# A change to a kernel

A Trainium2 kernel in raw Bass. Each change is traced through the code before it is run; then its result is given, and at the end why.

## The inputs

From the reference program:

~~~python
kernel_name = 'mk_perceiver_d1_seqx_r4_1b7396'
~~~

The reference program's inputs, by name, type and shape:

~~~text
x: float32 [4, 256, 256]
ctx_1024: float32 [4, 4096, 256]
mask_BxS2_bk0: bool [4, 4096]
L0_xattn_g1: float32 [256]
L0_xattn_b1: float32 [256]
L0_xattn_g2: float32 [256]
L0_xattn_b2: float32 [256]
L0_xattn_Wq: float32 [256, 1024]
L0_xattn_Wkv: float32 [256, 2048]
L0_xattn_Wout: float32 [1024, 256]
L0_attn_Qw: float32 [256, 256]
L0_attn_Kw: float32 [256, 256]
L0_attn_Vw: float32 [256, 256]
L0_ffn_wqkv: float32 [2, 256, 1536]
L0_ffn_q_scale: float32 [2, 64]
L0_ffn_k_scale: float32 [2, 64]
L0_ffn_wo: float32 [2, 512, 256]
L0_ffn_ln_g: float32 [2, 256]
L0_ffn_ln_b: float32 [2, 256]
L0_ffn_w1: float32 [2, 256, 1364]
L0_ffn_b1: float32 [2, 1364]
L0_ffn_w2: float32 [2, 682, 256]
L0_ffn_b2: float32 [2, 256]
~~~

## The kernel

This version passes the check below. Parts that the changes do not touch are left out, as marked.

~~~python
from contextlib import ExitStack
import numpy as np
import concourse.bass as bass
from concourse import mybir
F32 = mybir.dt.float32
F32R = mybir.dt.float32r
I32 = mybir.dt.int32
U8 = mybir.dt.uint8
ALU = mybir.AluOpType
ACT = mybir.ActivationFunctionType
X_AXIS = mybir.AxisListType.X
P = 128
BIG = 3.0e38
# ... lines 14 to 17 left out
H, DH = 16, 64
# ... lines 19 to 23 left out
NG = H // 2
GU = 2 * QT
TILES = B * QT
ITEMS = 1 + NCH
PLAN = 2 * ITEMS + 2
# ... lines 29 to 39 left out
def prepare_stage(nc, t, sems, args):
# ... lines 41 to 48 left out
    with nc.Block() as block:
# ... lines 50 to 69 left out
        def _(act):
            act.wait_ge(s["x_var"], 1)
            act.activation(t.x_std[:], t.x_mv[:, :, 1], ACT.Sqrt, bias=t.eps[:]).then_inc(s["x_std"], 1)
            for loaded, raw, (hi, lo) in weights:
                act.wait_ge(s[loaded], 16)
                act.activation(hi[:], raw[:], ACT.Copy).then_inc(s["hi_done"], 1)
# ... lines 76 to 80 left out
        def _(dve):
            dve.memset(t.mask8[:], 1)
# ... lines 83 to 93 left out
            then(dve.tensor_tensor_scan(upto, t.ones[0:B, :], flags, 0.0, ALU.mult, ALU.add))
            then(dve.tensor_scalar(place, flags, -1001.0, 1000.0, ALU.mult, ALU.add))
            then(dve.tensor_tensor(place, place, upto, ALU.add))
# ... lines 97 to 99 left out
            then(dve.tensor_tensor(hits, hits, t.first_key[:].unsqueeze(1).broadcast_to([B, NCH, NCH]), ALU.mult))
            then(dve.tensor_reduce(t.plan_rows[:, 0:NCH], hits, X_AXIS, ALU.add))
# ... lines 102 to 104 left out
            then(dve.tensor_scalar(slots, slots, t.next_slot[:], None, ALU.mult))
            then(dve.tensor_scalar(t.plan_rows[:, 2 * ITEMS:PLAN - 1], upto[:, NCH - 1:NCH], 1.0, None, ALU.add))
# ... lines 107 to 116 left out
            for k in range(TILES):
                dve.tensor_scalar(t.raw[:, 1 + k // QT, k % QT, :], t.x[:, k, :], t.x_mv[:, k, 0:1], t.x_rstd[:, k:k + 1],
                                  ALU.subtract, ALU.mult)
            dve.wait_ge(s["plan_moved"], 16)
            flat = t.plan_flat[:].rearrange("p (b c) -> p b c", b=B)
            for b in range(1, B):
                then(dve.tensor_tensor(flat[:, b, PLAN - 1:PLAN], flat[:, b - 1, PLAN - 1:PLAN],
                                       flat[:, b - 1, PLAN - 2:PLAN - 1], ALU.add))
            dve.tensor_copy(t.plan[:], t.plan_flat[:]).then_inc(s["plan_done"], 1)
            low_parts(dve, 0)
            low_parts(dve, 2)
            dve.wait_ge(s["params_loaded"], 64)
# ... lines 129 to 134 stand in the diff
        "stats_done", "var", "std", "rstd_done", "z_ready", "z_turned", "wide", "x_hi", "x_ready",
        "k_done", "k_hi", "k_ready", "v_done", "v_act", "v_dve",
        "s_done", "s_read", "bias_ready", "alpha_ready", "p_ready", "t_done", "pt_act", "pt_dve",
        "pv_done", "rescaled", "o_added", "dve_step", "pool_step",
        "o_norm", "o_turned", "ot_hi", "ot_lo", "out_done", "x_added")
    s = {n: sems(n) for n in names}
    tokens = args["ctx_1024"].rearrange("b n d -> (b n) d")
    mask_row = args["mask_BxS2_bk0"].rearrange("b (o n) -> o (b n)", o=1)
    wk = [w[:, :, 0:H * DH] for w in t.wkv]
    wv = [w[:, :, H * DH:2 * H * DH] for w in t.wkv]
    q_banks = [t.turn[0], t.turn[1], t.proj]
    k_banks = [t.proj[:], t.s_ps[0][:, 0:2, :].rearrange("p u n -> p (u n)"), t.turn[0][:], t.turn[1][:]]
    v_banks = [t.proj, t.turn[0], t.turn[1], t.proj]
    def counts(eng, b):
        n = eng.value_load(t.plan[0:1, bass.ds(b * PLAN + 2 * ITEMS, 1)], min_val=1, max_val=ITEMS)
        before = eng.value_load(t.plan[0:1, bass.ds(b * PLAN + 2 * ITEMS + 1, 1)], min_val=0, max_val=(B - 1) * ITEMS)
        return n, before
    def value_part(u):
        return t.v[:, u % 2, (u // 2) * 512:(u // 2 + 1) * 512]
    with nc.Block() as block:
        @block.sync
        def _(sp):
            with sp.Fori(0, B) as b:
                count, before = counts(sp, b)
                with sp.Fori(0, count) as i:
                    n = before + i
                    first_key = sp.value_load(t.plan[0:1, bass.ds(b * PLAN + i, 1)], min_val=0, max_val=B * CTX - CH)
                    sp.wait_ge(s["z_ready"], n + 1)
                    sp.dma_start(t.raw[:, 0, :, :], tokens[bass.ds(first_key, CH), :].rearrange("(t p) d -> p t d", p=P)).then_inc(s["raw_loaded"], 16)
                    sp.wait_ge(s["pen_used"], n + 1)
                    sp.dma_start(t.mask8[:, 0, :], mask_row[:, bass.ds(first_key, CH)].partition_broadcast(P)).then_inc(s["pen_loaded"], 16)
        @block.tensor
        def _(pe):
            def queries(b):
                pe.wait_ge(s["x_added"], 2 * b + 2)
                for u in range(4):
                    if u == 3:
                        pe.wait_ge(s["q_ready"], 4 * b + 1)
# ... lines 173 to 179 left out
            def turn_tokens(m):
                pe.wait_ge(s["z_ready"], m + 1)
                for kc in range(KC):
                    for kt in range(KT):
                        last = pe.transpose(t.proj[:, (kc * KT + kt) * P:(kc * KT + kt + 1) * P],
                                            t.z[:, kt, kc * P:(kc + 1) * P], t.ident[:])
                last.then_inc(s["z_turned"], 1)
            def project_keys(m, u):
                if u == 0:
                    pe.wait_ge(s["x_ready"], m + 1)
                if u == 1:
                    pe.wait_ge(s["s_read"], 8 * m + 1)
                for half in range(2):
                    mt = 2 * u + half
                    for kc in range(KC):
                        last = split_product(pe, k_banks[u][:, half * CH:(half + 1) * CH],
                                             [w[:, kc, mt * P:(mt + 1) * P] for w in wk],
                                             [x[:, kc, :] for x in t.xt], kc == 0, kc == KC - 1)
                last.then_inc(s["k_done"], 1)
            def project_values(n, u):
                if u == 0:
                    pe.wait_ge(s["k_ready"], 4 * n + 1)
                if u == 1 or u == 2:
                    pe.wait_ge(s["k_ready"], 4 * n + u + 2)
                if u == 3:
                    pe.wait_ge(s["v_act"], 2 * n + 1)
                for kc in range(KC):
                    last = split_product(pe, v_banks[u][:], [x[:, kc, u % 2 * P:(u % 2 + 1) * P] for x in t.xt],
                                         [w[:, kc, (u // 2) * 512:(u // 2 + 1) * 512] for w in wv], kc == 0, kc == KC - 1)
                last.then_inc(s["v_done"], 1)
            def scores(b, n, g):
                if g == 0:
                    pe.wait_ge(s["k_ready"], 4 * n + 2)
                    pe.wait_ge(s["q_ready"], 4 * b + 1)
# ... lines 214 to 221 left out
            def turn_probs(n, g):
                pe.wait_ge(s["p_ready"], 8 * n + g + 1)
                if g == 0:
                    pe.wait_ge(s["v_act"], 2 * n + 2)
                    pe.wait_ge(s["v_dve"], 2 * n + 1)
# ... lines 227 to 229 left out
                for u in range(GU):
                    for kt in range(KT):
                        last = pe.transpose(t.turn[u // 2][:, ((u % 2) * KT + kt) * P:((u % 2) * KT + kt + 1) * P],
                                            t.probs[g % 3][:, u, kt * P:(kt + 1) * P], t.ident[:])
                last.then_inc(s["t_done"], 1)
            def weighted_values(n, g):
                pe.wait_ge(s["pt_act"], 8 * n + g + 1)
                pe.wait_ge(s["pt_dve"], 8 * n + g + 1)
                pe.wait_ge(s["o_added"], 8 * n + g + NG)
# ... lines 239 to 244 left out
            def output_projection(b):
                pe.wait_ge(s["o_norm"], b + 1)
                for u in range(4):
                    if u >= 2:
                        pe.wait_ge(s["ot_lo"], 4 * b + u - 1)
                    for k in range(2):
                        for qt in range(QT):
                            last = pe.transpose(t.turn[u % 2][:, k * L + qt * P:k * L + (qt + 1) * P],
                                                t.onorm[:, qt, (2 * u + k) * P:(2 * u + k + 1) * P], t.ident[:])
                    last.then_inc(s["o_turned"], 1)
                pe.wait_ge(s["ot_lo"], 4 * b + 4)
                for qt in range(QT):
                    for k in range(8):
# ... lines 258 to 263 stand in the diff
            with pe.Fori(0, B) as b:
                count, before = counts(pe, b)
                pe.wait_ge(s["k_ready"], 4 * before + 1)
                queries(b)
# ... lines 268 to 293 stand in the diff
            def deviations(m):
                act.wait_ge(s["var"], m + 1)
                act.activation(t.std[:], t.mv[:, :, 1], ACT.Sqrt, bias=t.eps[:]).then_inc(s["std"], 1)
            def tokens_hi(m):
                act.wait_ge(s["wide"], m + 1)
                act.activation(t.xt[0][:].rearrange("p k n -> p (k n)"), t.wide[:].rearrange("p k n -> p (k n)"), ACT.Copy
                               ).then_inc(s["x_hi"], 1)
            def keys_hi(m, u):
                act.wait_ge(s["k_done"], 4 * m + u + 1)
                pair = k_banks[u].rearrange("p (m n) -> p m n", m=2)
                heads = t.kp[0:DH, 4 * u:4 * u + 4, :].rearrange("p (m o) n -> p m o n", o=2)
                act.activation(heads[:, :, 0, :], pair[0:DH], ACT.Copy)
                act.activation(heads[:, :, 1, :], pair[DH:P], ACT.Copy).then_inc(s["k_hi"], 1)
            def softmax_part(n, g):
                act.wait_ge(s["bias_ready"], 8 * n + g + 1)
                act.wait_ge(s["rescaled"], 8 * n + g + 1)
                act.activation(t.alpha[:, GU * g:GU * (g + 1)], t.mdiff[:, GU * g:GU * (g + 1)], ACT.Exp,
                               scale=0.125).then_inc(s["alpha_ready"], 1)
                for u in range(GU):
                    at = GU * g + u
                    last = act.activation(t.probs[g % 3][:, u, :], t.s_sb[g % 2][:, u, :], ACT.Exp,
                                          bias=t.mbias[:, at:at + 1], scale=0.125, accum_out=t.rowsum[:, at:at + 1])
                last.then_inc(s["p_ready"], 1)
            def store_turned(n, g):
                act.wait_ge(s["t_done"], 8 * n + g + 1)
                if g >= 3:
# ... lines 320 to 325 stand in the diff
                keys_hi(0, u)
            with act.Fori(0, B) as b:
                count, before = counts(act, b)
                for u in range(4):
                    act.wait_ge(s["q_done"], 4 * b + u + 1)
                    pair = q_banks[u % 3][:].rearrange("p (m n) -> p m n", m=2)
                    for o in range(2):
                        for half in (slice(0, DH), slice(DH, P)):
                            last = act.activation(t.qh[half, 4 * u + o:4 * u + 4:2, :], pair[o * DH:(o + 1) * DH], ACT.Copy)
# ... lines 335 to 360 stand in the diff
                                   ).then_inc(s["ot_hi"], 1)
        @block.gpsimd
        def _(pool):
            with pool.Fori(0, B) as b:
                count, before = counts(pool, b)
                with pool.Fori(0, count) as i:
                    n = pool.snap(before + i)
                    for g in range(NG):
                        cols = slice(GU * g, GU * (g + 1))
                        if g == 0:
                            pool.wait_ge(s["state_zero"], b + 1)
                        pool.wait_ge(s["alpha_ready"], 8 * n + g + 1)
                        pool.wait_ge(s["o_added"], 8 * n + g + 1)
                        pool.tensor_tensor(t.o[:, cols, :], t.o[:, cols, :],
                                           t.alpha[:, cols].unsqueeze(2).broadcast_to([P, GU, DH]), ALU.mult)
                        pool.tensor_tensor(t.den[:, cols], t.den[:, cols], t.alpha[:, cols], ALU.mult).then_inc(s["pool_step"], 1)
                        pool.wait_ge(s["pool_step"], 8 * n + g + 1)
                        pool.wait_ge(s["p_ready"], 8 * n + g + 1)
                        pool.tensor_tensor(t.den[:, cols], t.den[:, cols], t.rowsum[:, cols], ALU.add).then_inc(s["rescaled"], 1)
        @block.vector
        def _(dve):
            dve.memset(t.tick[:], 0.0).then_inc(s["s_read"], 2)
            dve.memset(t.pen[:], 0.0).then_inc(s["o_added"], NG)
            dve.memset(t.mbias[:], 0.0).then_inc(s["rescaled"], NG)
            dve.memset(t.mdiff[:], 0.0).then_inc(s["pen_used"], 1)
            dve.memset(t.mnew[:], 0.0).then_inc(s["x_added"], 2)
            def slot_of(buffer, slot):
                return buffer[:, bass.ds(slot, 1)].rearrange("p o k n -> p (o k) n")
            def statistics(m, slot):
                for k in range(KT):
                    last = dve.bn_stats(t.stats[:, k, :], slot_of(t.raw, slot)[:, k, :])
                last.then_inc(s["stats_done"], 1)
            def variances(m):
                dve.wait_ge(s["stats_done"], m + 1)
                dve.memset(t.tick[:, 1:2], 0.0)
                for k in range(KT):
                    last = dve.bn_aggr(t.mv[:, k, :], t.stats[:, k, :])
                last.then_inc(s["var"], 1)
            def inverse_deviations(m):
                dve.wait_ge(s["std"], m + 1)
                dve.reciprocal(t.rstd[:], t.std[:]).then_inc(s["rstd_done"], 1)
            def normalised(m, slot):
                dve.wait_ge(s["rstd_done"], m + 1)
                for k in range(KT):
                    last = dve.tensor_scalar(t.z[:, k, :], slot_of(t.raw, slot)[:, k, :], t.mv[:, k, 0:1], t.rstd[:, k:k + 1],
                                             ALU.subtract, ALU.mult)
                last.then_inc(s["z_ready"], 1)
            def gained(m, slot):
                dve.wait_ge(s["z_turned"], m + 1)
                gain = t.gains[:, bass.ds(slot, 1), :].rearrange("p o n -> p (o n)")
                for kc in range(KC):
                    last = dve.tensor_scalar(t.wide[:, kc, :], t.proj[:, kc * CH:(kc + 1) * CH], gain[:, kc:kc + 1],
                                             gain[:, KC + kc:KC + kc + 1], ALU.mult, ALU.add)
                last.then_inc(s["wide"], 1)
            def tokens_lo(m):
                dve.wait_ge(s["x_hi"], m + 1)
                dve.tensor_tensor(t.xt[1][:], t.wide[:], t.xt[0][:].bitcast(F32), ALU.subtract).then_inc(s["x_ready"], 1)
            def keys_lo(m, u):
                dve.wait_ge(s["k_hi"], 4 * m + u + 1)
                pair = k_banks[u].rearrange("p (m n) -> p m n", m=2)
                hi = t.kp[0:DH, 4 * u:4 * u + 4, :].rearrange("p (m o) n -> p m o n", o=2).bitcast(F32)
# ... lines 422 to 427 stand in the diff
            normalised(0, 1)
            gained(0, 1)
            tokens_lo(0)
            for u in range(2):
                keys_lo(0, u)
            with dve.Fori(0, B) as b:
                count, before = counts(dve, b)
                dve.memset(t.mstate[:], -BIG)
                dve.memset(t.den[:], 0.0)
                dve.memset(t.o[:], 0.0).then_inc(s["state_zero"], 1)
                for u in range(4):
                    dve.wait_ge(s["q_hi"], 4 * b + u + 1)
                    pair = q_banks[u % 3][:].rearrange("p (m n) -> p m n", m=2)
                    for o in range(2):
                        for half in (slice(0, DH), slice(DH, P)):
                            last = dve.tensor_tensor(t.ql[half, 4 * u + o:4 * u + 4:2, :], pair[o * DH:(o + 1) * DH],
                                                     t.qh[half, 4 * u + o:4 * u + 4:2, :].bitcast(F32), ALU.subtract)
                    last.then_inc(s["q_ready"], 1)
                with dve.Fori(0, count) as i:
                    n = dve.snap(before + i)
                    slot = dve.value_load(t.plan[0:1, bass.ds(b * PLAN + ITEMS + i, 1)], min_val=0, max_val=B)
                    for g in range(NG + 5):
                        if g >= 5:
                            cols = slice(GU * (g - 5), GU * (g - 4))
# ... lines 452 to 463 stand in the diff
                            if g >= 2:
                                dve.wait_ge(s["p_ready"], 8 * n + g - 1)
                            dve.memset(t.tick[:, 0:1], 0.0)
                            for u in range(GU):
                                at = GU * g + u
                                last = dve.tensor_tensor_reduce(
                                    out=t.s_sb[g % 2][:, u, :], in0=t.s_ps[g % 2][:, u, :], in1=t.pen[:], scale=1.0,
                                    scalar=t.mstate[:, at:at + 1], op0=ALU.add, op1=ALU.max, accum_out=t.mnew[:, at:at + 1])
                            last.then_inc(s["s_read"], 1)
                            dve.wait_ge(s["s_read"], 8 * n + g + 3)
                            dve.tensor_tensor(t.mdiff[:, cols], t.mstate[:, cols], t.mnew[:, cols], ALU.subtract)
# ... lines 475 to 507 stand in the diff
                dve.wait_ge(s["dve_step"], b + 1)
                dve.tensor_tensor(t.onorm[:].rearrange("p q (h d) -> p h q d", h=H),
                                  t.o[:].rearrange("p (h q) d -> p h q d", q=QT),
                                  t.inv[:].rearrange("p (h q) -> p h q", q=QT).unsqueeze(3).broadcast_to([P, H, QT, DH]),
                                  ALU.mult).then_inc(s["o_norm"], 1)
                for u in range(4):
                    dve.wait_ge(s["ot_hi"], 4 * b + u + 1)
                    out, hi = (o[:, 2 * u:2 * u + 2, :].rearrange("p k n -> p (k n)") for o in (t.ot[1], t.ot[0]))
                    dve.tensor_tensor(out, t.turn[u % 2][:], hi.bitcast(F32), ALU.subtract).then_inc(s["ot_lo"], 1)
                for qt in range(QT):
                    dve.wait_ge(s["out_done"], 2 * b + qt + 1)
                    x = t.x[:, bass.ds(b * QT + qt, 1), :].rearrange("p o n -> p (o n)")
                    dve.tensor_tensor(x, x, t.s_ps[qt][:, 0, :], ALU.add).then_inc(s["x_added"], 1)
def split_blocks(w, k, cols):
    return [part[:, k, cols] for part in w]
def attend_stage(nc, t, sems, args):
    s = {n: sems(n) for n in (
        "w_loaded", "w_hi", "w_ready", "mask_loaded", "step", "var", "std", "z_ready", "turned", "xt_hi", "xt_ready",
        "qk_done", "qk_hi", "qk_ready", "v_done", "v_act", "v_dve", "s_done", "s_read", "bias_ready", "p_ready",
        "t_done", "pt_ready", "pv_done", "x_done")}
    with nc.Block() as block:
# ... lines 529 to 534 left out
        def _(pe):
# ... lines 536 to 552 left out
            for pair in range(4):
# ... lines 554 to 559 left out
                last.then_inc(s["v_done"], 1)
# ... lines 561 to 568 left out
            for b in range(B):
                pe.wait_ge(s["p_ready"], b + 1)
                pe.wait_ge(s["v_act"], 2)
                pe.wait_ge(s["v_dve"], 2)
# ... lines 573 to 582 left out
        def _(act):
            act.wait_ge(s["var"], 1)
            act.activation(t.std[:], t.mv[:, :, 1], ACT.Sqrt, bias=t.eps[:]).then_inc(s["std"], 1)
            for k in range(3):
                act.wait_ge(s["w_loaded"], 48)
                act.activation(t.w[k][0][:], t.w_raw[k][:], ACT.Copy).then_inc(s["w_hi"], 1)
            for a in range(4):
                half, kc = a // 2, a % 2
                act.wait_ge(s["turned"], a + 1)
                act.activation(t.xt[0][:, kc, half * 512:half * 512 + 512], t.bank[a][:], ACT.Copy).then_inc(s["xt_hi"], 1)
            for c in range(8):
                half, which, mt = c // 4, c % 4 // 2, c % 2
                act.wait_ge(s["qk_done"], c + 1)
                act.activation((t.qt, t.kt)[which][0][:, mt, half * 512:half * 512 + 512], t.bank[(4 + c) % 8][:], ACT.Copy
                               ).then_inc(s["qk_hi"], 1)
            for pair in (0, 2):
                act.wait_ge(s["v_done"], pair + 1)
                act.activation(t.v[:, 2 * pair:2 * pair + 2, :].rearrange("p k n -> p (k n)"), t.bank[4 + pair][:], ACT.Copy
                               ).then_inc(s["v_act"], 1)
# ... lines 602 to 609 left out
        def _(dve):
# ... lines 611 to 615 left out
            for k in range(TILES):
                last = dve.bn_stats(t.stats[:, k, :], t.x[:, k, :])
            then(last)
            for k in range(TILES):
                last = dve.bn_aggr(t.mv[:, k, :], t.stats[:, k, :])
            last.then_inc(s["var"], 1)
            dve.wait_ge(s["std"], 1)
            then(dve.reciprocal(t.rstd[:], t.std[:]))
            for k in range(TILES):
                dve.tensor_scalar(t.z[:, k, :], t.x[:, k, :], t.mv[:, k, 0:1], t.rstd[:, k:k + 1], ALU.subtract, ALU.mult
# ... lines 626 to 639 left out
            for pair in (1, 3):
                dve.wait_ge(s["v_done"], pair + 1)
                dve.tensor_copy(t.v[:, 2 * pair:2 * pair + 2, :].rearrange("p k n -> p (k n)"), t.bank[4 + pair][:]
                                ).then_inc(s["v_dve"], 1)
            dve.wait_ge(s["mask_loaded"], 16)
            for b in range(B):
                dve.wait_ge(s["s_done"], b + 1)
                for qt in range(QT):
                    at = 2 * b + qt
                    last = dve.tensor_tensor_reduce(
                        out=t.s_sb[:, at, :], in0=t.bank[b][:, qt * L:(qt + 1) * L], in1=t.causal[:, qt, :], scale=1.0,
                        scalar=-BIG, op0=ALU.add, op1=ALU.max, accum_out=t.mx[:, at:at + 1])
                then(last)
                dve.tensor_scalar(t.bias[:, 2 * b:2 * b + 2], t.mx[:, 2 * b:2 * b + 2], -1.0 / 16.0, None, ALU.mult
# ... lines 654 to 658 left out
            for b in range(B):
                dve.wait_ge(s["pv_done"], b + 1)
                for qt in range(QT):
                    at = 2 * b + qt
                    last = dve.scalar_tensor_tensor(out=t.x[:, at, :], in0=t.bank[b][:, qt * D:(qt + 1) * D],
                                                    scalar=t.inv[:, at:at + 1], in1=t.x[:, at, :], op0=ALU.mult, op1=ALU.add)
# ... lines 665 to 681 left out
def transformer_stage(nc, t, sems, args, out):
    names = (
# ... lines 684 to 687 left out
        "o_turned", "o_hi", "o_ready", "e_done", "e_added", "half_stats", "stats_shifted", "var", "std", "mv_ready",
# ... lines 689 to 697 left out
    with nc.Block() as block:
        @block.sync
        def _(sp):
# ... lines 701 to 706 left out
            with sp.Fori(0, DEPTH) as l:
                def layer(name):
                    return args[f"L0_ffn_{name}"][bass.ds(l, 1)]
# ... lines 710 to 730 left out
                stats = t.stats[:].rearrange("p (b q) n -> p b q n", q=2)
                load(t.stats[1:P, :, 6:12], t.tail_stats[0:P - 1, :, :], "stats_shifted")
                load(stats[0:1, :, 1, 6:12], tails[P - 1:P, :, 0, :], "stats_shifted")
# ... lines 734 to 751 left out
        def _(pool):
            pool.memset(t.tick[:], 0.0)
# ... lines 754 to 758 left out
            def split(parts, raw, loads, base):
                hi, lo = parts
                pool.wait_ge(s["stage_loaded"], loads)
                pool.tensor_tensor(t.tick[:, 1:2], t.tick[:, 0:1], t.tick[:, 0:1], ALU.add)
# ... lines 763 to 770 left out
            with pool.Fori(0, DEPTH) as l:
                def cosines(i):
# ... lines 773 to 775 left out
                    for w in range(2):
                        last = pool.tensor_tensor(
                            t.cos_part[:, w, :, :], t.qk_sb[i % 2][:, w, :].rearrange("p (h d) -> p h d", h=LH),
                            t.cos[:, i % 2, w, :].unsqueeze(1).broadcast_to([P, LH, LDH]), ALU.mult)
# ... lines 780 to 782 left out
                for q in range(QT):
                    pool.tensor_tensor(t.cos[:, q], t.rot_cos[:, q], t.scales[:], ALU.mult)
                    for a, b in ((0, 32), (32, 0)):
                        last = pool.tensor_tensor(t.sin[:, q, :, a:a + 32], t.rot_sin[:, q, :, a:a + 32],
                                                  t.scales[:, :, b:b + 32], ALU.mult)
# ... lines 788 to 799 left out
                pool.tensor_tensor(t.y[:], t.y[:], t.b2[:].unsqueeze(1).broadcast_to([P, TILES, D]), ALU.add).then_inc(s["b2_added"], 1)
# ... lines 801 to 923 left out
        def _(act):
            act.wait_ge(s["first_var"], 1)
            act.activation(t.std[:], t.mv[:, :, 1], ACT.Sqrt, bias=t.eps[:]).then_inc(s["first_std"], 1)
            act.wait_ge(s["stage_loaded"], 16)
            act.activation(t.wqkv[0][:].rearrange("p k n -> p (k n)"), t.staging[:], ACT.Copy).then_inc(s["first_hi"], 1)
            with act.Fori(0, DEPTH) as l:
                def store_tile(i, w):
# ... lines 931 to 936 left out
                    act.activation(dst, t.bank[w][:], ACT.Copy).then_inc(s["qkv_copied"], 1)
# ... lines 938 to 946 left out
                def store_heads(i):
                    q = slice((i % 2) * P, (i % 2 + 1) * P)
                    for c in range(3):
                        act.wait_ge(s["c_done"], 24 * l + 3 * i + c + 1)
                        bank = t.bank[3 + c][:].rearrange("p (k n) -> p k n", k=4)
                        if c < 2:
                            act.activation(t.qh[:, 4 * c:4 * c + 4, q], bank, ACT.Copy).then_inc(s["c_hi"], 1)
                        else:
                            act.activation(t.kp[0:LDH, 0:LH:2, q], bank[0:LDH], ACT.Copy)
                            act.activation(t.kp[0:LDH, 1:LH:2, q], bank[LDH:P], ACT.Copy).then_inc(s["c_hi"], 1)
                def attend(b, j):
                    n = 32 * l + 8 * b
                    if j < LH + 2:
# ... lines 960 to 966 left out
                        if j >= 2 and j % 2:
# ... lines 968 to 971 left out
                            act.activation(t.pt[h % 2][:].rearrange("p k q -> p (k q)"), t.bank[3][:, 0:3 * P], ACT.Copy
                                           ).then_inc(s["pt_act"], 1)
                def store_output(b):
                    for q in range(QT):
                        act.wait_ge(s["o_turned"], 8 * l + 2 * b + q + 1)
                        act.activation(t.ot[0][:, q, :, :].rearrange("p k n -> p (k n)"), t.bank[(6, 3)[q]][:], ACT.Copy).then_inc(s["o_hi"], 1)
                for a in range(4):
                    half, kc = a // 2, a % 2
                    act.wait_ge(s["turned"], 8 * l + a + 1)
                    act.activation(t.xt[0][:, kc, 2 * half:2 * half + 2, kc:kc + L], halves(t.bank[a]), ACT.Copy).then_inc(s["xt_hi"], 1)
                for step in ACT_ORDER:
                    {"B": store_tile, "N": find_norms, "C": store_heads, "D": attend, "E": store_output}[step[0]](*step[1:])
                act.wait_ge(s["var"], l + 1)
                act.activation(t.std[:], t.mv[:, :, 1], ACT.Sqrt, bias=t.eps[:]).then_inc(s["std"], 1)
                for a in range(4):
                    half, kc = a // 2, a % 2
                    act.wait_ge(s["wide_ready"], 4 * l + a + 1)
                    act.activation(t.xt[0][:, kc, 2 * half:2 * half + 2, 0:L + kc], t.wide[:, kc, 2 * half:2 * half + 2, 0:L + kc],
                                   ACT.Copy).then_inc(s["xt_hi"], 1)
# ... lines 991 to 996 left out
                def hidden_hi(k):
# ... lines 998 to 1000 left out
                    act.activation(t.u[0][:, k % 6, :], t.hidden[k % 2][:], ACT.Copy).then_inc(s["u_hi"], 1)
# ... lines 1002 to 1007 left out
        def _(dve):
# ... lines 1009 to 1015 left out
            at_first(dve.memset(t.stats[:], 0.0))
            for k in (6, 9):
                last = dve.memset(t.stats[0:1, 0:TILES:2, k:k + 1], 64.0)
# ... lines 1019 to 1026 left out
            at_first(dve.reciprocal(t.rstd[:], t.std[:]))
            for k in range(TILES):
                dve.tensor_scalar(t.y[:, k, :], t.x[:, k, :], t.mv[:, k, 0:1], t.rstd[:, k:k + 1], ALU.subtract, ALU.mult
# ... lines 1030 to 1033 left out
            with dve.Fori(0, DEPTH) as l:
# ... lines 1035 to 1041 left out
                def rotate_tile(i, part):
                    if part == 3:
                        sine_part(i)
                    elif part == 4:
                        add_parts(i)
                def sine_part(i):
# ... lines 1048 to 1053 left out
                    for a, b in ((0, 32), (32, 0)):
                        for w in range(2):
                            last = dve.tensor_tensor(t.sin_part[:, w, :, a:a + 32], qk[:, w, :, b:b + 32],
                                                     t.sin[:, i % 2, w, a:a + 32].unsqueeze(1).broadcast_to([P, LH, 32]), ALU.mult)
                    last.then_inc(s["sin_part"], 1)
                def add_parts(i):
                    dve.wait_ge(s["sin_part"], 8 * l + i + 1)
                    dve.wait_ge(s["squared"], 8 * l + i + 1)
                    dve.tensor_reduce(t.sums[:, i % 2], t.squares[:].rearrange("p w (h d) -> p (w h) d", h=LH), X_AXIS, ALU.add
# ... lines 1063 to 1067 left out
                    dve.tensor_tensor(t.rot_q[i % 2][:], t.cos_part[:, 0].unsqueeze(2).broadcast_to([P, LH, 2, LDH]),
                                      t.sin_part[:, 0].unsqueeze(2).broadcast_to([P, LH, 2, LDH]), ALU.add)
                    k_view = t.rot_k[i % 2][:].rearrange("p (h d) -> p h d", h=LH)
                    dve.tensor_tensor(k_view, t.cos_part[:, 1], t.sin_part[:, 1], ALU.add).then_inc(s["summed"], 1)
                def divide_norms(i):
# ... lines 1073 to 1077 left out
                    dve.tensor_scalar(t.q_norm[:, i, :], t.inverses[:, 0:LH], 8.0, None, ALU.mult)
                    dve.tensor_tensor(k_view, k_view, t.inverses[:, LH:2 * LH].unsqueeze(2).broadcast_to([P, LH, LDH]), ALU.mult
# ... lines 1080 to 1092 left out
                def normalise(b, half):
# ... lines 1094 to 1096 left out
                    for q in range(QT):
                        last = dve.tensor_tensor(t.o[:, q, half * L:(half + 1) * L].rearrange("p (h d) -> p h d", h=4), o[:, q],
                                                 t.inv[:, :, q].unsqueeze(2).broadcast_to([P, 4, LDH]), ALU.mult)
                    last.then_inc(s["o_half"], 1)
                def attend(b, j):
                    n = 32 * l + 8 * b
                    if j < LH + 2:
                        if j == 7:
                            normalise(b, 0)
                        if j < LH:
# ... lines 1107 to 1110 left out
                            for q, cols, _ in keys_of(j):
                                last = dve.tensor_tensor_reduce(
                                    out=t.p[j % 4][:, cols], in0=t.bank[4 + j % 2][:, cols], in1=t.window[:, cols], scale=1.0,
                                    scalar=-BIG, op0=ALU.add, op1=ALU.max, accum_out=t.mx[:, j, q:q + 1])
                            last.then_inc(s["s_read"], 1)
                            dve.wait_ge(s["s_read"], n + j + 1)
                            dve.scalar_tensor_tensor(out=t.bias[:, j, :], in0=t.mx[:, j, :], scalar=-1.0,
                                                     in1=t.q_norm[:, 2 * b:2 * b + 2, j], op0=ALU.mult, op1=ALU.mult
# ... lines 1119 to 1128 left out
                def store_output(b):
# ... lines 1130 to 1133 left out
                    for q in range(QT):
                        dve.wait_ge(s["e_done"], 8 * l + 2 * b + q + 1)
                        dve.tensor_tensor(t.y[:, 2 * b + q, :], t.y[:, 2 * b + q, :], t.bank[7 - q][:, 0:D], ALU.add
                                          ).then_inc(s["e_added"], 1)
                    dve.wait_ge(s["e_added"], 8 * l + 2 * b + 2)
                    for k in (2 * b, 2 * b + 1):
                        dve.bn_stats(t.stats[:, k, 0:6], t.y[:, k, 0:P])
# ... lines 1141 to 1155 left out
                for k in range(TILES):
                    last = dve.bn_aggr(t.mv[:, k, :], t.stats[:, k, :])
                last.then_inc(s["var"], 1)
                dve.wait_ge(s["std"], l + 1)
                dve.reciprocal(t.mv[:, :, 1], t.std[:]).then_inc(s["mv_ready"], 1)
                dve.wait_ge(s["mv_ready"], l + 1)
                dve.scalar_tensor_tensor(out=t.edge[:], in0=t.mv[0:1, 0:TILES:2, 0], scalar=-1.0, in1=t.mv[0:1, 0:TILES:2, 1],
                                         op0=ALU.mult, op1=ALU.mult).then_inc(s["edge_row"], 1)
                for k in range(TILES):
                    dve.tensor_scalar(t.z[:, k, 0:P], t.y[:, k, 0:P], t.mv[:, k, 0:1], t.mv[:, k, 1:2], ALU.subtract, ALU.mult)
                dve.wait_ge(s["mv_shifted"], 32 * l + 32)
                for k in range(TILES):
                    last = dve.tensor_scalar(t.z[:, k, P:D], t.y[:, k, P:D], t.mv_up[:, k, 0:1], t.mv_up[:, k, 1:2], ALU.subtract, ALU.mult)
# ... lines 1169 to 1171 left out
                dve.tensor_scalar(t.wide[:, 1, :, 0], t.bank[4][:, 0:B], t.ln[:, 0, 1:2], t.ln[:, 1, 1:2], ALU.mult, ALU.add)
                for a in range(4):
                    half, kc = a // 2, a % 2
                    dve.wait_ge(s["turned"], 8 * l + 4 + a + 1)
                    dve.tensor_scalar(t.wide[:, kc, 2 * half:2 * half + 2, kc:kc + L], halves(t.bank[a]), t.ln[:, 0, kc:kc + 1],
                                      t.ln[:, 1, kc:kc + 1], ALU.mult, ALU.add).then_inc(s["wide_ready"], 1)
                for a in range(4):
                    half, kc = a // 2, a % 2
                    dve.wait_ge(s["xt_hi"], 8 * l + 4 + a + 1)
                    lo, hi, full = (x[:, kc, 2 * half:2 * half + 2, 0:L + kc] for x in (t.xt[1], t.xt[0], t.wide))
                    low_part(lo, full, hi).then_inc(s["xt_ready"], 1)
                def gate(k):
# ... lines 1184 to 1187 left out
                    dve.scalar_tensor_tensor(out=t.hidden[k % 2][:], in0=t.pairs[k % 3][1][:], scalar=t.b1[:, 0, k % 6:k % 6 + 1],
                                             in1=t.gelu[k % 2][:], op0=ALU.add, op1=ALU.mult).then_inc(s["gated"], 1)
# ... lines 1190 to 1192 left out
                def add_down(half):
                    if half == 0:
                        dve.wait_ge(s["b2_added"], l + 1)
                    for k in range(4):
                        tile = 4 * half + k
                        dve.wait_ge(s["down_done"], 8 * l + tile + 1)
                        dve.tensor_tensor(t.y[:, tile, :], t.y[:, tile, :], t.bank[(4, 7)[tile % 2]][:, 0:D], ALU.add
# ... lines 1200 to 1210 left out
            dve.tensor_tensor(t.x[:], t.x[:], t.y[:], ALU.add).then_inc(s["result"], 1)
def latent_stages(nc, t, whole, sem_maker, args, out, stages):
    with ExitStack() as ctx:
        def sb(name, shape, dt=F32):
            return ctx.enter_context(nc.sbuf_tensor(f"a_{name}", shape, dt))
# ... lines 1216 to 1223 left out
        t.stats, t.mv = sb("stats", [P, TILES, 6]), sb("mv", [P, TILES, 2])
        t.std, t.rstd, t.mx, t.bias, t.rowsum, t.inv = (sb(n, [P, TILES]) for n in ("std", "rstd", "mx", "bias", "rowsum", "inv"))
# ... lines 1226 to 1236 left out
    with ExitStack() as ctx:
        def sb(name, shape, dt=F32):
            return ctx.enter_context(nc.sbuf_tensor(f"f_{name}", shape, dt))
# ... lines 1240 to 1254 left out
        t.wide = work[:, 2048:2048 + 2 * B * (L + 2)].rearrange("p (k b n) -> p k b n", k=KC, b=B)
# ... lines 1256 to 1268 left out
        t.stats, t.tail_stats, t.mv, t.mv_up = sb("stats", [P, TILES, 12]), sb("tail_stats", [P, TILES, 6]), sb("mv", [P, TILES, 2]), sb("mv_up", [P, TILES, 2])
        t.std, t.rstd = sb("std", [P, TILES]), sb("rstd", [P, TILES])
# ... lines 1271 to 1276 left out
        t.tick, t.tick_dve = sb("tick", [P, 2]), sb("tick_dve", [P, 1])
# ... lines 1278 to 1280 left out
def program(nc, args, out, stages=3):
    with ExitStack() as whole:
# ... lines 1283 to 1285 left out
        def sem_maker(ctx, prefix):
            return lambda name: ctx.enter_context(nc.semaphore(f"{prefix}_{name}"))
# ... lines 1288 to 1290 left out
        with ExitStack() as ctx:
            def sb(name, shape, dt=F32):
                return ctx.enter_context(nc.sbuf_tensor(name, shape, dt))
# ... lines 1294 to 1297 left out
            t.raw, t.mask8 = sb("raw", [P, 1 + B, KT, D]), sb("mask8", [P, 1 + B, CH], U8)
            t.plan = sb("plan", [1, B * PLAN], I32)
            with ExitStack() as inner:
                def raw(name, shape, dt=F32):
                    return inner.enter_context(nc.sbuf_tensor(name, shape, dt))
# ... lines 1303 to 1317 left out
            t.wide = sb("wide", [P, KC, CH])
            t.xt = parts("xt", [P, KC, CH])
            t.pen = sb("pen", [P, CH])
            t.tick, t.tick_pool = sb("tick", [P, 3]), sb("tick_pool", [P, 2])
            t.stats, t.mv, t.std, t.rstd = sb("stats", [P, 2, 6]), sb("mv", [P, 2, 2]), sb("std", [P, 2]), sb("rstd", [P, 2])
# ... lines 1323 to 1333 left out
            t.turn = [ctx.enter_context(nc.psum_tensor(f"turn{k}", [P, 512], F32)) for k in range(2)]
            t.proj = ctx.enter_context(nc.psum_tensor("proj", [P, 512], F32))
# ... lines 1336 to 1347 left out
def constants():
# ... lines 1349 to 1352 left out
    seen = np.where(j <= i, 0.0, -BIG).astype(np.float32)
# ... lines 1354 to 1384 left out
~~~

## The check

Each version is built for the chip and then run in the instruction-level simulator with its race detector on. The run must end, and the outputs must be finite and agree with the reference within bounds. A version can fail by a data race, a semaphore race, a deadlock, NaN or inf, wrong values, a read of memory that it has not written, or a refusal by the build. The simulator fills memory that was never written with NaN and refuses most reads of bytes that still belong to an earlier tile.

## Change 1, to the kernel above

~~~diff
--- before.py
+++ after.py
@@ -129,6 +129,10 @@
             for slot in range(1 + B):
                 last = dve.tensor_copy(t.gains[:, slot, :], t.norm[:, 0 if slot == 0 else 1, :])
             then(last)
+PE_BETWEEN = {(1, 1): ["K2", "K3"], (2, 0): [], (2, 1): ["V0", "V1", "V2"], (3, 1): ["V3"], (5, 0): ["turn"], (7, 1): ["K0"], (8, 1): ["K1"]}
+ACT_BETWEEN = {(0, 1): ["K2", "K3"], (1, 1): ["V0"], (2, 0): ["V2"], (3, 0): ["std"], (6, 0): ["x"], (8, 1): ["K0"], (9, 1): ["K1"]}
+DVE_BETWEEN = {(1, 0): ["stats"], (1, 1): ["var", "K2", "K3"], (2, 1): ["V1"], (3, 1): ["V3"], (4, 0): ["rstd"], (4, 1): ["z"],
+               (5, 1): ["wide"], (6, 1): ["x"], (9, 1): ["K0"], (10, 1): ["pen", "K1"]}
 def cross_stage(nc, t, sems, args):
     names = (
         "raw_loaded", "pen_loaded", "pen_used", "q_done", "q_hi", "q_ready", "state_zero",
@@ -258,6 +262,17 @@
                         last = split_product(pe, t.s_ps[qt][:, 0, :], [o[:, k, qt * P:(qt + 1) * P] for o in t.ot],
                                              [w[:, k, :] for w in t.wout], k == 0, k == 7)
                     last.then_inc(s["out_done"], 1)
+            def prepare(b, n, what):
+                if what == "turn":
+                    pe.wait_ge(s["v_dve"], 2 * n + 2)
+                    turn_tokens(n + 1)
+                elif what[0] == "V":
+                    project_values(n, int(what[1]))
+                elif what in ("K0", "K1"):
+                    project_keys(n + 1, int(what[1]))
+                else:
+                    pe.wait_ge(s["q_ready"], 4 * b + 4)
+                    project_keys(n, int(what[1]))
             turn_tokens(0)
             for u in range(2):
                 project_keys(0, u)
@@ -268,26 +283,16 @@
                 with pe.Fori(0, count) as i:
                     n = pe.snap(before + i)
                     for j in range(NG + 4):
-                        if j == 5:
-                            pe.wait_ge(s["v_dve"], 2 * n + 2)
-                            turn_tokens(n + 1)
+                        for what in PE_BETWEEN.get((j, 0), ()):
+                            prepare(b, n, what)
                         if j < NG:
                             scores(b, n, j)
-                        if j == 1:
-                            pe.wait_ge(s["q_ready"], 4 * b + 4)
-                            for u in (2, 3):
-                                project_keys(n, u)
-                        if j == 2:
-                            for u in range(3):
-                                project_values(n, u)
-                        if j == 3:
-                            project_values(n, 3)
                         if j >= 4:
                             weighted_values(n, j - 4)
                         if 2 <= j < NG + 2:
                             turn_probs(n, j - 2)
-                        if j == 7 or j == 8:
-                            project_keys(n + 1, j - 7)
+                        for what in PE_BETWEEN.get((j, 1), ()):
+                            prepare(b, n, what)
                 output_projection(b)
         @block.scalar
         def _(act):
@@ -320,6 +325,18 @@
                     act.wait_ge(s["pv_done"], 8 * n + g - 2)
                 act.activation(t.pt[g % 3][:, 0:2, :, :].rearrange("p u k q -> p (u k q)"), t.turn[0][:], ACT.Copy
                                ).then_inc(s["pt_act"], 1)
+            def prepare(n, what):
+                if what == "std":
+                    deviations(n + 1)
+                elif what == "x":
+                    tokens_hi(n + 1)
+                elif what[0] == "V":
+                    u = int(what[1])
+                    act.wait_ge(s["v_done"], 4 * n + u + 1)
+                    act.activation(value_part(u), v_banks[u][:], ACT.Copy).then_inc(s["v_act"], 1)
+                else:
+                    u = int(what[1])
+                    keys_hi(n + 1 if u < 2 else n, u)
             deviations(0)
             tokens_hi(0)
             for u in range(2):
@@ -335,26 +352,15 @@
                     last.then_inc(s["q_hi"], 1)
                 with act.Fori(0, count) as i:
                     n = act.snap(before + i)
-                    for g in range(NG + 2):
-                        if g == 2:
-                            act.wait_ge(s["v_done"], 4 * n + 3)
-                            act.activation(value_part(2), v_banks[2][:], ACT.Copy).then_inc(s["v_act"], 1)
-                        if g == 3:
-                            deviations(n + 1)
-                        if g == 6:
-                            tokens_hi(n + 1)
+                    for g in range(NG + 3):
+                        for what in ACT_BETWEEN.get((g, 0), ()):
+                            prepare(n, what)
                         if g < NG:
                             softmax_part(n, g)
-                        if g == 0:
-                            for u in (2, 3):
-                                keys_hi(n, u)
-                        if g == 1:
-                            act.wait_ge(s["v_done"], 4 * n + 1)
-                            act.activation(value_part(0), v_banks[0][:], ACT.Copy).then_inc(s["v_act"], 1)
-                        if g >= 2:
+                        if 2 <= g < NG + 2:
                             store_turned(n, g - 2)
-                        if g >= 8:
-                            keys_hi(n + 1, g - 8)
+                        for what in ACT_BETWEEN.get((g, 1), ()):
+                            prepare(n, what)
                 for u in range(4):
                     act.wait_ge(s["o_turned"], 4 * b + u + 1)
                     act.activation(t.ot[0][:, 2 * u:2 * u + 2, :].rearrange("p k n -> p (k n)"), t.turn[u % 2][:], ACT.Copy
@@ -422,6 +428,32 @@
                 lo = t.kp[DH:P, 4 * u:4 * u + 4, :].rearrange("p (m o) n -> p m o n", o=2)
                 dve.tensor_tensor(lo[:, :, 0, :], pair[0:DH], hi[:, :, 0, :], ALU.subtract)
                 dve.tensor_tensor(lo[:, :, 1, :], pair[DH:P], hi[:, :, 1, :], ALU.subtract).then_inc(s["k_ready"], 1)
+            def prepare(n, slot, what):
+                if what == "stats":
+                    dve.wait_ge(s["raw_loaded"], 16 * n + 16)
+                    dve.memset(t.tick[:, 2:3], 0.0)
+                    statistics(n + 1, slot)
+                elif what == "var":
+                    variances(n + 1)
+                elif what == "rstd":
+                    inverse_deviations(n + 1)
+                elif what == "z":
+                    normalised(n + 1, slot)
+                elif what == "wide":
+                    gained(n + 1, slot)
+                elif what == "x":
+                    tokens_lo(n + 1)
+                elif what == "pen":
+                    dve.wait_ge(s["pen_loaded"], 16 * n + 16)
+                    dve.tensor_scalar(t.pen[:], t.mask8[:, bass.ds(slot, 1), :].rearrange("p o n -> p (o n)"), -1.0, BIG,
+                                      ALU.add, ALU.mult).then_inc(s["pen_used"], 1)
+                elif what[0] == "V":
+                    u = int(what[1])
+                    dve.wait_ge(s["v_done"], 4 * n + u + 1)
+                    dve.tensor_copy(value_part(u), v_banks[u][:]).then_inc(s["v_dve"], 1)
+                else:
+                    u = int(what[1])
+                    keys_lo(n + 1 if u < 2 else n, u)
             statistics(0, 1)
             variances(0)
             inverse_deviations(0)
@@ -452,12 +484,8 @@
                             dve.wait_ge(s["pv_done"], 8 * n + g - 4)
                             dve.wait_ge(s["rescaled"], 8 * n + g - 4 + NG)
                             dve.tensor_tensor(t.o[:, cols, :], t.o[:, cols, :], t.pv_ps[:], ALU.add).then_inc(s["o_added"], 1)
-                        if g == 1:
-                            dve.wait_ge(s["raw_loaded"], 16 * n + 16)
-                            dve.memset(t.tick[:, 2:3], 0.0)
-                            statistics(n + 1, slot)
-                        if g == 4:
-                            inverse_deviations(n + 1)
+                        for what in DVE_BETWEEN.get((g, 0), ()):
+                            prepare(n, slot, what)
                         if g < NG:
                             cols = slice(GU * g, GU * (g + 1))
                             dve.wait_ge(s["s_done"], 8 * n + g + 1)
@@ -475,33 +503,14 @@
                             dve.tensor_scalar(t.mbias[:, cols], t.mnew[:, cols], -0.125, None, ALU.mult).then_inc(s["bias_ready"], 1)
                             dve.wait_ge(s["bias_ready"], 8 * n + g + 1)
                             dve.tensor_copy(t.mstate[:, cols], t.mnew[:, cols])
-                        if g == 1:
-                            variances(n + 1)
-                        if g == 4:
-                            normalised(n + 1, slot)
-                        if g == 1:
-                            for u in (2, 3):
-                                keys_lo(n, u)
-                        if g == 2 or g == 3:
-                            u = 2 * g - 3
-                            dve.wait_ge(s["v_done"], 4 * n + u + 1)
-                            dve.tensor_copy(value_part(u), v_banks[u][:]).then_inc(s["v_dve"], 1)
                         if 2 <= g < NG + 2:
                             dve.wait_ge(s["t_done"], 8 * n + g - 1)
                             if g - 2 >= 3:
                                 dve.wait_ge(s["pv_done"], 8 * n + g - 4)
                             dve.tensor_copy(t.pt[(g - 2) % 3][:, 2:4, :, :].rearrange("p u k q -> p (u k q)"), t.turn[1][:]
                                             ).then_inc(s["pt_dve"], 1)
-                        if g == 5:
-                            gained(n + 1, slot)
-                        if g == 6:
-                            tokens_lo(n + 1)
-                        if g == 10:
-                            dve.wait_ge(s["pen_loaded"], 16 * n + 16)
-                            dve.tensor_scalar(t.pen[:], t.mask8[:, bass.ds(slot, 1), :].rearrange("p o n -> p (o n)"), -1.0, BIG,
-                                              ALU.add, ALU.mult).then_inc(s["pen_used"], 1)
-                        if g == 9 or g == 10:
-                            keys_lo(n + 1, g - 9)
+                        for what in DVE_BETWEEN.get((g, 1), ()):
+                            prepare(n, slot, what)
                 dve.wait_ge(s["o_added"], 8 * (before + count) + NG)
                 dve.wait_ge(s["rescaled"], 8 * (before + count) + NG)
                 dve.reciprocal(t.inv[:], t.den[:]).then_inc(s["dve_step"], 1)
~~~

### Trace

1. Hunks in order.
 - Tables: `PE_BETWEEN`, `ACT_BETWEEN` and `DVE_BETWEEN` are keyed (step, 0 = before the step's main work, 1 = after it).
 - PE `prepare(b, n, what)`: calls `turn_tokens`, `project_values` and `project_keys`; touches `proj`, `turn[0]`, `turn[1]`, the key banks, and semaphores `v_dve`, `q_ready`, `k_done`, `v_done`.
 - PE loop: the inline `if j == ...` blocks go; table lookups come before `scores` and after `turn_probs`.
 - ACT `prepare`: deviations, `tokens_hi`, value copies (`v_act`), `keys_hi`.
 - ACT loop: range grows from NG + 2 to NG + 3; `store_turned` gains an upper bound.
 - DVE `prepare`: statistics through `pen`, value copies (`v_dve`), `keys_lo`.
 - DVE loop: inline blocks go; lookups come before the score work and after the `pt` copy.

2. PE, j = 0 and j = 1, n = 0. j = 0 has no table entry, so only `scores(b, 0, 0)` runs. At j = 1, `scores(b, 0, 1)` runs, then (1, 1) gives K2 and K3. Each reaches the `else` arm: `pe.wait_ge(s["q_ready"], 4 * b + 4)` then `project_keys(n, u)`. The removed block had that wait once before both keys; now it is executed twice with the same threshold, which is harmless. Neither `weighted_values` nor `turn_probs` runs at j = 1, so the order is the old one.

3. PE, j = 2. The removed block stood right after `scores`:
 `if j == 2: for u in range(3): project_values(n, u)`
 and `turn_probs(n, j - 2)` came after it. The new table has `(2, 0): []` and `(2, 1): ["V0", "V1", "V2"]`. The new order at j = 2 is therefore `scores(b, 0, 2)`, `turn_probs(0, 0)`, then V0, V1, V2. Question: does `turn_probs(0, 0)` need anything that V0 to V2 produce?

4. `turn_probs(n, g)` has, for g == 0:
 `pe.wait_ge(s["v_act"], 2 * n + 2)`
 `pe.wait_ge(s["v_dve"], 2 * n + 1)`
 With n = 0 these need `v_act` >= 2 and `v_dve` >= 1. The printed lines that raise `v_act` in this stage are ACT's value copies, and those that raise `v_dve` are DVE's. The initial increments in DVE's opening memsets cover `s_read`, `o_added`, `rescaled`, `pen_used` and `x_added`; neither `v_act` nor `v_dve` is among them. PE lines 173 to 179, 214 to 221, 227 to 229 and 239 to 244 are left out; no printed line suggests an increment of these there.

5. ACT, n = 0. At g = 0 it runs `softmax_part(0, 0)`, then K2 and K3 through `keys_hi`, which need `k_done` 3 and 4, given by PE's j = 1. At g = 1 it runs `softmax_part(0, 1)`, then (1, 1) V0: `act.wait_ge(s["v_done"], 4 * n + u + 1)`, that is `v_done` >= 1. V2 at (2, 0) needs `v_done` >= 3. `v_done` rises only at the end of `project_values`, on PE. PE is in-order in its waits, and V0 now stands behind the wait of step 4. So `v_done` stays at 0, ACT stays at V0, `v_act` stays at 0, and PE stays at `v_act` >= 2. That is a closed cycle: PE waits on ACT, ACT waits on PE.

6. Does any other engine break it? DVE at g = 2: the score work for g = 2 needs `s_done` 3, met by PE's `scores` at j = 2, and `p_ready` 1, met by ACT's g = 0. Then comes `dve.wait_ge(s["t_done"], 8 * n + g - 1)`, that is `t_done` >= 1, which only `turn_probs(0, 0)` raises. V1 in the new DVE table is `(2, 1)`, after that `pt` copy, whereas the removed `if g == 2 or g == 3` block stood before it. So DVE waits for `t_done` while PE's `turn_probs(0, 0)` also needs `v_dve` >= 1 from DVE's V1. This is a second cycle, independent of the first: even with values projected in time, PE and DVE would hold each other.

7. Pool: after `alpha_ready` and `p_ready` for g = 0 and 1 it reaches g = 2 and waits for `alpha_ready` 3, which ACT never gives. It raises none of `v_done`, `v_act`, `v_dve`. SP only moves raw tokens and the mask. Nothing outside the cycle can release it.

8. Is any earlier fault possible before the stall? Up to PE's `turn_probs(0, 0)` the instruction order on PE equals the old one minus V0 to V2. On ACT it equals the old order up to V0. On DVE, g = 1 runs `stats` before the scores and `var`, K2, K3 after, as the removed blocks did; `raw_loaded` 16 and the `tick` memset travel with `stats`. `prepare` in each engine uses names in scope: `t`, `s`, `value_part`, `v_banks`, and the DVE `slot` passed in. No operand is new, so nothing is refused on that account.

9. Remaining placements, briefly.
 - PE V3 at (3, 1) follows `turn_probs(n, 1)`, which carries no g == 0 waits, so it would be reachable.
 - PE `turn` at (5, 0) keeps its `v_dve` 2n + 2 wait and comes before `scores`, as before.
 - K0 and K1 at (7, 1) and (8, 1) match the old ends.
 - ACT K0 and K1 at (8, 1) and (9, 1) match; g = 10 is an empty trip, since `g < NG + 2` shuts out `store_turned`.
 - DVE `z` at (4, 1) now follows the `pt` copy of g = 4, whose `t_done` 3 comes from PE's j = 4, ahead of `turn_tokens`; no cycle there.
 - DVE `pen` then K1 at (10, 1) keep the old order.
 - V1 and V2 written to `turn[0]` and `turn[1]` after `turn_probs(n, 0)` would also land on banks whose probabilities may not have been copied out, but that point is never reached.

10. Weighing. The PE to ACT cycle on `v_act`/`v_done`, and the PE to DVE cycle on `v_dve`/`t_done`, occur on the first item of the first batch, on every schedule, since each is an in-order wait on an increment placed behind another wait. The possible bank overwrite lies beyond the stall. The forecast is that the run stops with PE, ACT and DVE waiting on each other.

Verdict before the run: it deadlocks (chance of passing: 2 in 100).

### Result

The version deadlocked.

~~~text
DeadlockException: Deadlock detected!
simulate(): machine quiescent with 8 timeline(s) still parked — deadlock:
  Core 0: PE waits for ACT, ACT waits for PE.
  The program has branches, so an instruction said to be still to come may never run.
  Core 0: PE is stuck at I-469 (RegisterAlu, just before kernel.py:236): cross_v_act (Sem136) is 0 and must be >= 2. ACT I-988 (Activation, kernel.py:336) would add 1, but ACT is stuck at it; 1 more instruction would add to it.
  Core 0: ACT is stuck at I-988 (Activation, kernel.py:336): cross_v_done (Sem135) is 0 and must be >= 1. PE I-487 (Matmult, kernel.py:37) would add 1, but comes 15 instructions after I-469, where PE is stuck; 3 more instructions would add to it.
  Core 0: SP is stuck at I-5503 (FusedRegOps, just before kernel.py:167): cross_z_ready (Sem127) is 1 and must be >= 2. DVE I-1476 (TensorScalarPtr, kernel.py:411) would add 1, but comes 36 instructions after I-1433, where DVE is stuck.
  Core 0: DVE is stuck at I-1433 (TensorCopy, kernel.py:510): cross_t_done (Sem143) is 0 and must be >= 1. PE I-478 (Matmult, kernel.py:236) would add 1, but comes 8 instructions after I-469, where PE is stuck; 7 more instructions would add to it.
  Core 0: PL is stuck at I-1170 (EventSemaphore, just before kernel.py:380): cross_alpha_ready (Sem141) is 2 and must be >= 3. ACT I-959 (Activation, kernel.py:315) adds 1 on each pass of its loop, and ACT is stuck in tha
~~~

## Trying a fix

Steps 5 and 6 found both cycles: PE stuck at `cross_v_act` 0, needing 2, with ACT stuck at `cross_v_done` 0, needing 1; and DVE stuck at `cross_t_done` 0, needing 1, with its V1 behind. Both V entries of step 2 must precede `turn_probs`.

~~~diff
--- before.py
+++ after.py
@@ -130,7 +130,7 @@
                 last = dve.tensor_copy(t.gains[:, slot, :], t.norm[:, 0 if slot == 0 else 1, :])
             then(last)
-PE_BETWEEN = {(1, 1): ["K2", "K3"], (2, 0): [], (2, 1): ["V0", "V1", "V2"], (3, 1): ["V3"], (5, 0): ["turn"], (7, 1): ["K0"], (8, 1): ["K1"]}
+PE_BETWEEN = {(1, 1): ["K2", "K3"], (2, 0): ["V0", "V1", "V2"], (3, 1): ["V3"], (5, 0): ["turn"], (7, 1): ["K0"], (8, 1): ["K1"]}
 ACT_BETWEEN = {(0, 1): ["K2", "K3"], (1, 1): ["V0"], (2, 0): ["V2"], (3, 0): ["std"], (6, 0): ["x"], (8, 1): ["K0"], (9, 1): ["K1"]}
-DVE_BETWEEN = {(1, 0): ["stats"], (1, 1): ["var", "K2", "K3"], (2, 1): ["V1"], (3, 1): ["V3"], (4, 0): ["rstd"], (4, 1): ["z"],
+DVE_BETWEEN = {(1, 0): ["stats"], (1, 1): ["var", "K2", "K3"], (2, 0): ["V1"], (3, 1): ["V3"], (4, 0): ["rstd"], (4, 1): ["z"],
                (5, 1): ["wide"], (6, 1): ["x"], (9, 1): ["K0"], (10, 1): ["pen", "K1"]}
 def cross_stage(nc, t, sems, args):
~~~

PE projects V0 to V2 after `k_ready` 4n + 4, which DVE raises at g = 1. ACT's V0 and V2 and DVE's V1 then supply every count that `turn_probs(n, 0)` needs. The projections now precede `scores` at j = 2, but DVE's V1 needs no score of that step. V3 stays after `turn_probs(n, 1)`; the remaining risk is an unseen wait in lines 227 to 229, likely only on `pt` copies. Chance of passing: 91 in 100.

The patched version passed the check.

The run passes: with both edits the cycles are gone. Neither edit ran alone, and the patched version was not run on a chip. The patch moves V0 to V2 on PE and V1 on DVE ahead of the waits that closed the cycles. On PE `scores(b, n, 2)` now follows V0 to V2, and on DVE the score work of g = 2 follows V1. The original order, with the value work between the score work and `turn_probs` or the `t_done` wait, would also do, but the tables have no slot there.

- "after `k_ready` 4n + 4": only V2 waits for that; V0 needs 4n + 1, V1 4n + 3.
- "every count": `turn_probs` also needs `p_ready`, from `softmax_part`.

The forecast's word on lines 227 to 229 is a guess.

## Why change 1 failed

The deciding rule comes from the code's own waits: an engine runs its stream in order, so what raises a count may not stand, directly or through another engine, behind the wait for it. Before the change, V0 to V2 stood between `scores` and `turn_probs` on PE, and V1 before the `t_done` wait on DVE. The Trainium skill's page "Debugging Trainium Hangs" lists an unsatisfiable set of semaphore waits as a cause of hangs, so a chip would hang too (not run).

The trace in hindsight. The forecast before the failing run was right. Steps 3 to 5 decided it, and the message bears them out. Step 6's second cycle stands in the code; that it would deadlock by itself was not run. Step 7's Pool wait for `alpha_ready` 3 is printed too. In the patched version V1 and V2 again precede `turn_probs(n, 0)`, so the bank overwrite doubted in step 9 is absent; its effect was not run. V3 keeps the late place that the change gave it on PE and DVE, and step 9's reading that it is reachable agrees with the pass. Step 4 noted left-out PE lines, and the printed zero for `cross_v_act` settles that doubt for `v_act`; the message does not print `v_dve`.

To carry over. When inline blocks in per-engine loops become table slots, compare each block's old place with every wait between it and its new slot, and check whether that wait needs an increment the moved block produces or enables on another engine. For a block moved earlier, as in the patch, check whether its own waits need anything that it now precedes.
